# A change to a kernel

A Trainium2 kernel in Tile for eight cores. Each change is traced through the code before it is run; then its result is given, and at the end why.

## The inputs

From the reference program:

~~~python
kernel_name = 'mk_recurrent_d1_jaxref_r4_74a9dc'
~~~

The reference program's inputs, by name, type and shape, before any split over the cores:

~~~text
L0_attn_x: bfloat16 [8, 512, 256]
L0_attn_Wq: bfloat16 [256, 256]
L0_attn_bq: bfloat16 [256]
L0_attn_Wdown: bfloat16 [256, 64]
L0_attn_bdown: bfloat16 [64]
L0_attn_Wup: bfloat16 [64, 512]
L0_attn_bup: bfloat16 [512]
L0_attn_Wout: bfloat16 [256, 256]
L0_attn_bout: bfloat16 [256]
L0_ffn_W_qkv: bfloat16 [256, 768]
L0_ffn_b_qkv: bfloat16 [768]
L0_ffn_W_gate: bfloat16 [256, 8]
L0_ffn_b_gate: bfloat16 [8]
L0_ffn_W_experts: bfloat16 [8, 256, 256]
L0_ffn_b_experts: bfloat16 [8, 256]
~~~

## The kernel

This version passes the check below.

~~~python
import ml_dtypes
import numpy as np
import concourse.bass as bass
import concourse.tile as tile
from concourse import mybir
from concourse.libnrt import (
    PhysicalAddress,
    get_dma_mask_from_physical,
    logical_to_physical_core_id,
)
_N_CORES = 8
F32 = mybir.dt.float32
BF16 = mybir.dt.bfloat16
ACTF = mybir.ActivationFunctionType
ALU = mybir.AluOpType
AX = mybir.AxisListType
ENG = mybir.EngineType
T, D, H, HD, E, DL = 512, 256, 16, 16, 8, 64
NT = T // 128
NG = 4
def input_shard_spec():
    return {"L0_attn_x": (("core_a", "core_b", "hbm"), None, None)}
def _view(t, off, dims):
    b = t[:] if not isinstance(t, bass.AP) else t
    return bass.AP(b.tensor, b.offset + off, [b.ap[0], *[list(d) for d in dims]])
def _route(arm):
    base = arm.logical - arm.logical % 8
    phys = lambda r: logical_to_physical_core_id(base + r, arm.node_id_4, trn_type="TRN2")
    dst = phys(0)
    masks = [get_dma_mask_from_physical(phys(r), dst) for r in range(8)]
    return arm.logical % 8, masks, PhysicalAddress.from_phys(dst, node_id=arm.node_id_4)
def kernel(tc: tile.TileContext, ins: dict, outs: list) -> None:
    nc = tc.nc
    ins = {k: v[tuple(slice(None) for _ in v.shape)] for k, v in ins.items()}
    x_in = ins["L0_attn_x"][0]
    out = outs[0][:, :, :]
    ident_d = nc.inline_tensor(np.eye(128, dtype=np.float32).astype(ml_dtypes.bfloat16), name="ident_c")
    ind_d = nc.inline_tensor(np.repeat(np.eye(8, dtype=np.float32), 16, axis=0).astype(ml_dtypes.bfloat16), name="ind_c")
    with (
        tc.tile_pool(name="const", bufs=1) as cp,
        tc.tile_pool(name="work", bufs=2) as wp,
        tc.tile_pool(name="pp", bufs=4) as pp,
        tc.tile_pool(name="dram", bufs=1, space=bass.MemoryType.DRAM) as dp,
    ):
        recv = cp.tile([128, 8, NT, D], BF16, name="recv")
        with tc.collective(
            replica_groups=[list(range(8))], shared_outs=[recv[:]], sems=NT
        ) as cc:
            with tc.manual_schedule(engines={ENG.PE, ENG.SP}):
                _body(tc, nc, ins, x_in, out, ident_d, ind_d, cp, wp, pp, dp, recv, cc)
def _body(tc, nc, ins, x_in, out, ident_d, ind_d, cp, wp, pp, dp, recv, cc):
    pa = tc.tile_pool(name="pa", bufs=8, space=bass.MemoryType.PSUM)
    mp = pa.__enter__()
    x_sb = cp.tile([128, NT, D], BF16, name="x_sb")
    xv = x_in.rearrange("(t p) d -> p t d", p=128)
    nc.sync.dma_start(out=x_sb[:, 0:2, :], in_=xv[:, 0:2, :])
    nc.scalar.dma_start(out=x_sb[:, 2:4, :], in_=xv[:, 2:4, :])
    ident = cp.tile([128, 128], BF16, name="ident")
    nc.sync.dma_start(out=ident[:], in_=ident_d[:, :])
    wqkv = cp.tile([128, 2, 3 * D], BF16, name="wqkv")
    wqv = ins["L0_ffn_W_qkv"].rearrange("(k p) c -> p k c", p=128)
    nc.sync.dma_start(out=wqkv[:, 0, :], in_=wqv[:, 0, :])
    nc.scalar.dma_start(out=wqkv[:, 1, :], in_=wqv[:, 1, :])
    bqkv = cp.tile([1, 3 * D], BF16, name="bqkv")
    nc.scalar.dma_start(out=bqkv[:], in_=ins["L0_ffn_b_qkv"].unsqueeze(0))
    wg = cp.tile([128, 2, E], BF16, name="wg")
    nc.sync.dma_start(out=wg[:], in_=ins["L0_ffn_W_gate"].rearrange("(k p) c -> p k c", p=128))
    bg = cp.tile([128, E], BF16, name="bg")
    nc.sync.dma_start(out=bg[:], in_=ins["L0_ffn_b_gate"].unsqueeze(0).broadcast_to([128, E]))
    wdn = cp.tile([128, 2, DL], BF16, name="wdn")
    nc.sync.dma_start(out=wdn[:], in_=ins["L0_attn_Wdown"].rearrange("(k p) c -> p k c", p=128))
    bdn = cp.tile([1, DL], BF16, name="bdn")
    nc.sync.dma_start(out=bdn[:], in_=ins["L0_attn_bdown"].unsqueeze(0))
    wup = cp.tile([128, 2 * D], BF16, name="wup")
    nc.gpsimd.memset(wup[:], 0.0)
    nc.sync.dma_start(out=wup[0:DL, :], in_=ins["L0_attn_Wup"][:, :])
    nc.sync.dma_start(out=wup[DL:DL + 1, :], in_=ins["L0_attn_bup"].unsqueeze(0))
    wq = cp.tile([128, 2, D], BF16, name="wq")
    nc.sync.dma_start(out=wq[:], in_=ins["L0_attn_Wq"].rearrange("(k p) c -> p k c", p=128))
    bqb = cp.tile([128, D], BF16, name="bqb")
    nc.sync.dma_start(out=bqb[:], in_=ins["L0_attn_bq"].unsqueeze(0).broadcast_to([128, D]))
    we = cp.tile([128, 2, E, D], BF16, name="we")
    for k in range(2):
        nc.sync.dma_start(
            out=we[:, k, :, :],
            in_=ins["L0_ffn_W_experts"][:, k * 128:(k + 1) * 128, :].rearrange("e p f -> p e f"),
        )
    be = cp.tile([128, D], BF16, name="be")
    nc.gpsimd.memset(be[:], 0.0)
    nc.sync.dma_start(out=be[0:E, :], in_=ins["L0_ffn_b_experts"][:, :])
    nc.sync.dma_start(out=be[32:33, :], in_=ins["L0_ffn_b_qkv"][2 * D:3 * D].unsqueeze(0))
    wo = cp.tile([128, 2, D], BF16, name="wo")
    nc.sync.dma_start(out=wo[:], in_=ins["L0_attn_Wout"].rearrange("(k p) c -> p k c", p=128))
    bo = cp.tile([128, D], BF16, name="bo")
    nc.sync.dma_start(out=bo[:], in_=ins["L0_attn_bout"].unsqueeze(0).broadcast_to([128, D]))
    ones = cp.tile([1, 1], BF16, name="ones")
    nc.vector.memset(ones[:], 1.0)
    eps = cp.tile([128, 1], F32, name="eps")
    nc.vector.memset(eps[:], 1e-5)
    kbd = [cp.tile([128, T // 16, 128], BF16, name=f"kbd{i}") for i in range(2)]
    vbd = [cp.tile([128, T // 16, 128], BF16, name=f"vbd{i}") for i in range(2)]
    warm = cp.tile([128, 512], BF16, name="warm")
    nc.vector.memset(warm[:], 0.0)
    nc.vector.memset(kbd[0][:], 0.0)
    ind = cp.tile([128, 8], BF16, name="ind")
    nc.gpsimd.dma_start(out=ind[:], in_=ind_d[:, :])
    latT = cp.tile([128, T], BF16, name="latT")
    nc.gpsimd.memset(latT[DL:128, :], 0.0)
    nc.gpsimd.memset(latT[DL:DL + 1, :], 1.0)
    vF = cp.tile([128, NT, H, HD + 1], BF16, name="vF")
    nc.gpsimd.memset(vF[:, :, :, HD:HD + 1], 1.0)
    cT = cp.tile([128, T], BF16, name="cT")
    nc.gpsimd.memset(cT[:], 0.0)
    nc.gpsimd.memset(cT[32:33, :], 1.0)
    io = cp.tile([128, E], F32, name="io")
    for e in range(E):
        nc.gpsimd.memset(io[:, e:e + 1], float(e))
    for z in (vbd[0], kbd[1], vbd[1]):
        nc.gpsimd.memset(z[:], 0.0)
    wps = mp.tile([128, 512], F32, name="wps", tag="b")
    for _ in range(13):
        nc.tensor.matmul(wps[:], lhsT=warm[:, 0:128], rhs=warm[:], start=True, stop=True)
    st = cp.tile([128, NT, 6], F32, name="st")
    mv = cp.tile([128, NT, 2], F32, name="mv")
    sd = cp.tile([128, NT], F32, name="sd")
    rstd = cp.tile([128, NT], F32, name="rstd")
    xn = cp.tile([128, NT, D], BF16, name="xn")
    xnT = cp.tile([128, 2, T], BF16, name="xnT")
    nc.scalar.activation(out=sd[:, 0:1], in_=eps[:], func=ACTF.Sqrt)
    for hf in range(2):
        h2 = slice(2 * hf, 2 * hf + 2)
        for t in (2 * hf, 2 * hf + 1):
            nc.vector.bn_stats(out=st[:, t, :], in_=x_sb[:, t, :])
            nc.vector.bn_aggr(out=mv[:, t, :], in_=st[:, t, :])
        nc.scalar.activation(out=sd[:, h2], in_=mv[:, h2, 1], func=ACTF.Sqrt, bias=eps[:, 0:1])
    edum = cp.tile([128, 1], F32, name="edum")
    nc.scalar.activation(out=edum[:], in_=sd[:, 3:4], func=ACTF.Exp, scale=0.0)
    def ln(hf):
        h2 = slice(2 * hf, 2 * hf + 2)
        nc.vector.reciprocal(out=rstd[:, h2], in_=sd[:, h2])
        pt = mp.tile([128, 2, 512], BF16, name="pt", tag="b")
        for t in (2 * hf, 2 * hf + 1):
            nc.vector.tensor_scalar(
                out=xn[:, t, :], in0=x_sb[:, t, :], scalar1=mv[:, t, 0:1], scalar2=rstd[:, t:t + 1],
                op0=ALU.subtract, op1=ALU.mult,
            )
            for k in range(2):
                nc.tensor.transpose(
                    out=pt[:, k, (t % 2) * 128:(t % 2 + 1) * 128], in_=xn[:, t, k * 128:(k + 1) * 128],
                    identity=ident[:]
                )
        nc.vector.tensor_copy(out=xnT[:, :, hf * 256:hf * 256 + 256], in_=pt[:, :, 0:256])
    def head(g, j):
        o, b = divmod(g, 2)
        return 8 * b + 2 * j + o
    bF = cp.tile([128, 4], F32, name="bF")
    bd = cp.tile([DL, 1], F32, name="bd")
    def biases():
        pbq = mp.tile([128, 512], F32, name="pbq", tag="b")
        for b in range(2):
            for i in range(2):
                nc.tensor.matmul(pbq[:, 2 * b + i:2 * b + i + 1],
                                 lhsT=bqkv[0:1, i * D + 128 * b:i * D + 128 * b + 128], rhs=ones[0:1, 0:1],
                                 start=True, stop=True)
        nc.tensor.matmul(pbq[0:DL, 8:9], lhsT=bdn[0:1, :], rhs=ones[0:1, 0:1], start=True, stop=True)
        nc.vector.tensor_copy(out=bF[:], in_=pbq[:, 0:4])
        nc.vector.tensor_copy(out=bd[:], in_=pbq[0:DL, 8:9])
    qkF = [cp.tile([128, 2, T], BF16, name=f"qkF{g}") for g in range(NG)]
    def projF(b, lo, hi):
        cs = slice(lo, hi)
        for i in range(2):
            ps = mp.tile([128, 512], F32, name="ps", tag="b")
            for k in range(2):
                nc.tensor.matmul(ps[:, 0:hi - lo], lhsT=wqkv[:, k, i * D + 128 * b:i * D + 128 * b + 128],
                                 rhs=xnT[:, k, cs], start=(k == 0), stop=(k == 1))
            bias = bF[:, 2 * b + i:2 * b + i + 1]
            if i == 1:
                nc.scalar.activation(out=qkF[b][:, i, cs], in_=ps[:, 0:hi - lo], func=ACTF.Identity, bias=bias)
            else:
                nc.vector.tensor_scalar(out=qkF[b][:, i, cs], in0=ps[:, 0:hi - lo], scalar1=bias, scalar2=None,
                                        op0=ALU.add)
        if hi == T:
            nc.sync.dma_start(out=qkF[2 + b][0:112, :, :], in_=qkF[b][16:128, :, :])
    def projVF(t2):
        ps = mp.tile([128, 512], F32, name="ps", tag="b")
        for t in (2 * t2, 2 * t2 + 1):
            for k in range(2):
                nc.tensor.matmul(
                    ps[:, (t % 2) * D:(t % 2 + 1) * D], lhsT=xnT[:, k, t * 128:(t + 1) * 128],
                    rhs=wqkv[:, k, 2 * D:3 * D], start=(k == 0), stop=(k == 1),
                )
        nc.vector.tensor_copy(
            out=vF[:, 2 * t2:2 * t2 + 2, :, 0:HD], in_=ps[:].rearrange("p (t h d) -> p t h d", t=2, h=H)
        )
    moe_sb = cp.tile([128, NT, D], F32, name="moe_sb")
    s_sb = cp.tile([128, NT, D], F32, name="s_sb")
    acc = {}
    def scores(us, sc):
        for kt in range(NT):
            for i, (c, g, j) in enumerate(us):
                r = slice(32 * j, 32 * j + 16)
                nc.tensor.matmul(
                    sc[:, i, kt * 128:(kt + 1) * 128], lhsT=qkF[g][r, 1, kt * 128:(kt + 1) * 128],
                    rhs=qkF[g][r, 0, c * 128:(c + 1) * 128], start=True, stop=True,
                )
    def pvmul(us, p):
        for i, (c, g, j) in enumerate(us):
            if c not in acc:
                acc[c] = [accp.tile([128, H, HD + 1], F32, name="accF", tag="acc"), 0]
            a = acc[c][0]
            h = head(g, j)
            for kt in range(NT):
                nc.tensor.matmul(a[:, h, :], lhsT=p[:, i, kt * 128:(kt + 1) * 128], rhs=vF[:, kt, h, :],
                                 start=(kt == 0), stop=(kt == NT - 1))
            acc[c][1] += 1
            if acc[c][1] == H:
                fin1(c)
    zt = {}
    def fin1(c):
        a = acc[c][0]
        rec = wp.tile([128, H], F32, name="recF")
        nc.vector.reciprocal(out=rec[:], in_=a[:, :, HD])
        z = cp.tile([128, D], F32, name=f"z{c}")
        nc.vector.tensor_tensor(out=z[:].rearrange("p (h d) -> p h d", h=H), in0=a[:, :, 0:HD],
                                in1=rec[:].unsqueeze(2).broadcast_to([128, H, HD]), op=ALU.mult)
        zt[c] = z
    def fin2(c):
        z = zt[c]
        nc.vector.tensor_tensor(out=z[:], in0=z[:], in1=moe_sb[:, c, :], op=ALU.add)
        th = wp.tile([128, D], F32, name="th")
        nc.scalar.activation(out=th[:], in_=z[:], func=ACTF.Tanh, scale=0.5)
        u = wp.tile([128, D], F32, name="u")
        nc.vector.tensor_tensor(out=u[:], in0=z[:], in1=s_sb[:, c, :], op=ALU.mult)
        w = wp.tile([128, D], F32, name="w")
        nc.vector.scalar_tensor_tensor(out=w[:], in0=th[:], scalar=1.0, in1=u[:], op0=ALU.add, op1=ALU.mult)
        y = cp.tile([128, D], BF16, name=f"y{c}")
        nc.vector.tensor_tensor(out=y[:], in0=w[:], in1=x_sb[:, c, :], op=ALU.add)
        send(c, y)
    def send(c, y):
        for arm in tc.SwitchCoreId([ENG.Pool]):
            rank, masks, dst = _route(arm)
            cc.remote_dma(
                recv[:, rank, c, :], y[:], remote_sem=cc.sems[c], pid=dst.pnc, routing_id=dst.rid,
                dma_engine_mask=masks[rank],
            )
    def store(c):
        ov = out.rearrange("r (c p) d -> c p r d", p=128)
        for arm in tc.SwitchCoreId([ENG.Pool, ENG.SP]):
            rank, masks, dst = _route(arm)
            if rank == 0:
                cc.wait_inc(cc.sems[c], sum(m.bit_count() for m in masks), acquire=[recv[:, :, c, :]])
                nc.sync.dma_start(out=ov[c], in_=recv[:, :, c, :])
    NB = T // 8
    bo2 = cp.tile([128, D], F32, name="bo2")
    nc.gpsimd.tensor_scalar(out=bo2[:], in0=bo[:], scalar1=0.5, scalar2=None, op0=ALU.mult)
    qd = cp.tile([128, NT, HD, H], BF16, name="qd")
    kd = cp.tile([128, NT, HD, H], BF16, name="kd")
    vn = cp.tile([128, NT, H, HD], BF16, name="vn")
    qD = dp.tile([T, D], BF16, name="qD")
    kD = dp.tile([T, D], BF16, name="kD")
    vD = dp.tile([T, D], BF16, name="vD")
    oD = dp.tile([T, D], BF16, name="oD")
    dD = dp.tile([T, H], F32, name="dD")
    qx = [cp.tile([128, NB // 2, H], BF16, name=f"qx{i}") for i in range(2)]
    def lat(hf):
        cs = slice(hf * 256, hf * 256 + 256)
        pl = mp.tile([128, 512], F32, name="pl", tag="b")
        for k in range(2):
            nc.tensor.matmul(pl[0:DL, 0:256], lhsT=wdn[:, k, :], rhs=xnT[:, k, cs], start=(k == 0), stop=(k == 1))
        nc.vector.tensor_scalar(out=latT[0:DL, cs], in0=pl[0:DL, 0:256], scalar1=bd[:, 0:1], scalar2=None, op0=ALU.add)
    def L_proj(t):
        ts_ = slice(t * 128, (t + 1) * 128)
        pk = mp.tile([128, 512], F32, name="pk", tag="b")
        nc.tensor.matmul(pk[:], lhsT=latT[:, ts_], rhs=wup[:], start=True, stop=True)
        pkv = pk[:].rearrange("p (g d) -> p g d", g=H)
        nc.scalar.copy(out=kd[:, t, :, :], in_=pkv[:, :, 0:16].rearrange("p g d -> p d g"))
        nc.scalar.copy(out=vn[:, t, :, :], in_=pkv[:, :, 16:32])
        pq = mp.tile([128, 512], F32, name="pq", tag="b")
        for k in range(2):
            nc.tensor.matmul(pq[:, 0:D], lhsT=xnT[:, k, ts_], rhs=wq[:, k, :], start=(k == 0), stop=(k == 1))
        nc.vector.tensor_tensor(
            out=qd[:, t, :, :], in0=pq[:, 0:D].rearrange("p (h d) -> p d h", h=H),
            in1=bqb[:].rearrange("p (h d) -> p d h", h=H), op=ALU.add,
        )
    def L_shuffle(hf):
        rows, tt = slice(hf * 256, hf * 256 + 256), slice(2 * hf, 2 * hf + 2)
        n = slice(hf * (NB // 2), (hf + 1) * (NB // 2))
        for sb, dr in ((kd, kD), (qd, qD), (vn, vD)):
            nc.sync.dma_start(out=dr[rows, :].rearrange("(t p) c -> p t c", p=128),
                              in_=sb[:, tt, :, :].rearrange("p t a b -> p t (a b)"))
        for eng, dr, bd_ in ((nc.sync, kD, kbd), (nc.gpsimd, vD, vbd)):
            src = dr[rows, :].rearrange("(n t) (d g) -> t d n g", t=8, d=16)
            for t8 in range(8):
                eng.dma_start(out=bd_[hf][16 * t8:16 * t8 + 16, :, 16 * t8:16 * t8 + 16], in_=src[t8])
            if dr is kD:
                nc.sync.dma_start(out=qx[hf][:], in_=qD[rows, :].rearrange("(n t) (d h) -> (t d) n h", t=8, d=16))
    et, dn = {}, {}
    def L_scores(hf):
        ps = mp.tile([128, NB // 2, H], F32, name="psS", tag="b")
        for n in range(NB // 2):
            nc.tensor.matmul(ps[:, n, :], lhsT=kbd[hf][:, n, :], rhs=qx[hf][:, n, :], start=True, stop=True)
        et[hf] = wp.tile([128, NB // 2, H], BF16, name="et")
        nc.scalar.activation(out=et[hf][:], in_=ps[:], func=ACTF.Exp, scale=0.25)
    def L_den(hf):
        rows = slice(hf * 256, hf * 256 + 256)
        pd = mp.tile([128, NB // 2, H], F32, name="psD", tag="b")
        nc.tensor.matmul(pd[0:8].rearrange("p n h -> p (n h)"), lhsT=ind[:], rhs=et[hf][:].rearrange("p n h -> p (n h)"),
                         start=True, stop=True)
        dS = wp.tile([8, NB // 2, H], F32, name="dS")
        nc.vector.tensor_copy(out=dS[:], in_=pd[0:8])
        nc.sync.dma_start(out=dD[rows, :].rearrange("(n t) h -> t n h", t=8), in_=dS[:])
    def L_pv(hf):
        rows = slice(hf * 256, hf * 256 + 256)
        po = mp.tile([128, NB // 2, H], F32, name="psO", tag="b")
        for n in range(NB // 2):
            nc.tensor.matmul(po[:, n, :], lhsT=vbd[hf][:, n, :], rhs=et[hf][:, n, :], start=True, stop=True)
        oS = wp.tile([128, NB // 2, H], BF16, name="oS")
        nc.vector.tensor_copy(out=oS[:], in_=po[:])
        nc.sync.dma_start(out=oD[rows, :].rearrange("(n t) (d h) -> (t d) n h", t=8, d=16), in_=oS[:])
        dt_ = wp.tile([128, 2, H], F32, name="dt")
        nc.sync.dma_start(out=dt_[:], in_=dD[rows, :].rearrange("(t p) h -> p t h", p=128))
        ot = wp.tile([128, 2, HD, H], BF16, name="ot")
        nc.sync.dma_start(out=ot[:].rearrange("p t d h -> p t (d h)"), in_=oD[rows, :].rearrange("(t p) c -> p t c", p=128))
        dn[hf] = [dt_, ot]
    def L_tr(hf):
        dt_, ot = dn[hf]
        rc = wp.tile([128, 2, H], F32, name="rcL")
        nc.vector.reciprocal(out=rc[:], in_=dt_[:])
        o = wp.tile([128, 2, H, HD], BF16, name="oL")
        po = mp.tile([128, 2, 2, 256], BF16, name="po", tag="b")
        for i in range(2):
            nc.vector.tensor_tensor(out=o[:, i, :, :].rearrange("p h d -> p d h"), in0=ot[:, i, :, :],
                                    in1=rc[:, i, :].unsqueeze(1).broadcast_to([128, HD, H]), op=ALU.mult)
            for k in range(2):
                nc.tensor.transpose(out=po[:, i, k, 0:128], in_=_view(o, i * D + k * 128, [[1, 128]]), identity=ident[:])
        oT = wp.tile([128, 2, 2, 128], BF16, name="oT")
        nc.vector.tensor_copy(out=oT[:], in_=po[:, :, :, 0:128])
        dn[hf] = oT
    def L_out(hf):
        oT = dn[hf]
        pso = mp.tile([128, 2, D], F32, name="pso", tag="b")
        for i in range(2):
            for k in range(2):
                nc.tensor.matmul(pso[:, i, :], lhsT=oT[:, i, k, :], rhs=wo[:, k, :], start=(k == 0), stop=(k == 1))
        nc.vector.scalar_tensor_tensor(
            out=s_sb[:, 2 * hf:2 * hf + 2, :], in0=pso[:], scalar=0.5,
            in1=bo2[:].unsqueeze(1).broadcast_to([128, 2, D]), op0=ALU.mult, op1=ALU.add,
        )
    def gating1():
        pg = mp.tile([128, 512], F32, name="pg", tag="b")
        for t in range(NT):
            for k in range(2):
                nc.tensor.matmul(pg[:, t * E:(t + 1) * E], lhsT=xnT[:, k, t * 128:(t + 1) * 128],
                                 rhs=wg[:, k, :], start=(k == 0), stop=(k == 1))
        lg = cp.tile([128, NT, E], F32, name="lg")
        nc.vector.tensor_tensor(
            out=lg[:], in0=pg[:, 0:NT * E].rearrange("p (t e) -> p t e", t=NT),
            in1=bg[:].unsqueeze(1).broadcast_to([128, NT, E]), op=ALU.add,
        )
        m8 = cp.tile([128, NT, E], F32, name="m8")
        i8 = cp.tile([128, NT, E], mybir.dt.uint32, name="i8")
        for t in range(NT):
            nc.vector.max(out=m8[:, t, :], in_=lg[:, t, :])
            nc.vector.max_index(out=i8[:, t, :], in_max=m8[:, t, :], in_values=lg[:, t, :])
        idx = cp.tile([128, NT, 2], F32, name="idx")
        nc.vector.tensor_copy(out=idx[:], in_=i8[:, :, 0:2])
        dl = cp.tile([128, NT, E], F32, name="dl")
        nc.vector.tensor_tensor(out=dl[:], in0=lg[:], in1=m8[:, :, 0:1].broadcast_to([128, NT, E]), op=ALU.subtract)
        eg = cp.tile([128, NT, E], F32, name="eg")
        nc.scalar.activation(out=eg[:], in_=dl[:], func=ACTF.Exp)
        sg = cp.tile([128, NT], F32, name="sg")
        nc.vector.tensor_reduce(out=sg[:], in_=eg[:], axis=AX.X, op=ALU.add)
        rg = cp.tile([128, NT], F32, name="rg")
        nc.vector.reciprocal(out=rg[:], in_=sg[:])
        mk = cp.tile([128, NT, 2, E], F32, name="mk")
        iob = io[:].unsqueeze(1).broadcast_to([128, NT, E])
        for i in range(2):
            nc.vector.tensor_tensor(out=mk[:, :, i, :], in0=iob, in1=idx[:, :, i:i + 1].broadcast_to([128, NT, E]),
                                    op=ALU.is_equal)
        nc.gpsimd.tensor_tensor(out=mk[:, :, 0, :], in0=mk[:, :, 0, :], in1=mk[:, :, 1, :], op=ALU.add)
        nc.gpsimd.tensor_tensor(out=eg[:], in0=eg[:], in1=rg[:].unsqueeze(2).broadcast_to([128, NT, E]), op=ALU.mult)
        cb = cp.tile([128, NT, E], BF16, name="cb")
        nc.gpsimd.tensor_tensor(out=cb[:], in0=eg[:], in1=mk[:, :, 0, :], op=ALU.mult)
        return cb
    def gating2(cb):
        pc = mp.tile([128, 1024], BF16, name="pc", tag="b")
        for t in range(NT):
            nc.tensor.transpose(out=pc[0:E, t * 128:(t + 1) * 128], in_=cb[:, t, :], identity=ident[:])
        nc.vector.tensor_copy(out=cT[0:E, :], in_=pc[0:E, 0:T])
        cd = dp.tile([E, T], BF16, name="cd")
        nc.sync.dma_start(out=cd[:], in_=cT[0:E, :])
        cbc = cp.tile([128, E, T], BF16, name="cbc")
        nc.sync.dma_start(out=cbc[:], in_=cd[:].unsqueeze(0).broadcast_to([128, E, T]))
        return cT, cbc
    st_moe = {}
    def moe_xs(e0):
        cT, cbc = st_moe["c"]
        if e0 == 0:
            st_moe["xs"] = cp.tile([128, E, 2, T], BF16, name="xs")
        xs = st_moe["xs"]
        for e in (e0, e0 + 1):
            nc.vector.tensor_tensor(
                out=xs[:, e, :, :], in0=xnT[:], in1=cbc[:, e, :].unsqueeze(1).broadcast_to([128, 2, T]), op=ALU.mult
            )
    def moe_mm(t, part):
        cT, xs = st_moe["c"][0], st_moe["xs"]
        ts_ = slice(t * 128, (t + 1) * 128)
        if part == 0:
            st_moe[t] = mp.tile([128, 512], F32, name="pm", tag="b")
            nc.tensor.matmul(st_moe[t][:, 0:D], lhsT=cT[:, ts_], rhs=be[:], start=True, stop=False)
        pm = st_moe[t]
        for e in range(4 * part, 4 * part + 4):
            for k in range(2):
                nc.tensor.matmul(pm[:, 0:D], lhsT=xs[:, e, k, ts_], rhs=we[:, k, e, :],
                                 start=False, stop=(e == E - 1 and k == 1))
        if part == 1:
            nc.vector.tensor_copy(out=moe_sb[:, t, :], in_=pm[:, 0:D])
    for _ in range(1):
        ln(0)
        ln(1)
        biases()
        projF(0, 0, 256)
        lat(0)
        projF(0, 256, T)
        cb = gating1()
        L_proj(0)
        lat(1)
        L_proj(1)
        L_shuffle(0)
        projF(1, 0, T)
        projVF(0)
        st_moe["c"] = gating2(cb)
        L_proj(2)
        L_proj(3)
        L_shuffle(1)
        projVF(1)
    pa.__exit__(None, None, None)
    with (
        tc.tile_pool(name="sc", bufs=2, space=bass.MemoryType.PSUM, reuse_waits="tile") as scp,
        tc.tile_pool(name="acc", bufs=1, space=bass.MemoryType.PSUM, reuse_waits="tile") as accp,
        tc.tile_pool(name="misc", bufs=1, space=bass.MemoryType.PSUM, reuse_waits="tile") as mp,
    ):
        units = [(c, g, j) for c in range(NT) for g in range(NG) for j in range(4)]
        groups = [units[0:2]] + [units[i:i + 3] for i in range(2, 62, 3)] + [units[62:64]]
        bg = {}
        def at(i, *fns):
            bg.setdefault(i, []).extend(fns)
        for i in range(4):
            at(i, lambda i=i: moe_xs(2 * i))
        at(3, lambda: L_scores(0))
        at(4, lambda: L_den(0))
        at(5, lambda: L_pv(0))
        at(6, lambda: moe_mm(0, 0))
        at(7, lambda: moe_mm(0, 1))
        at(8, lambda: L_scores(1))
        at(9, lambda: L_den(1))
        at(10, lambda: L_pv(1))
        at(11, lambda: moe_mm(1, 0))
        at(12, lambda: moe_mm(1, 1))
        at(13, lambda: L_tr(0))
        at(14, lambda: L_out(0), lambda: fin2(0), lambda: fin2(1), lambda: store(0), lambda: store(1))
        at(15, lambda: moe_mm(2, 0))
        at(16, lambda: moe_mm(2, 1))
        at(17, lambda: L_tr(1))
        at(18, lambda: L_out(1))
        at(19, lambda: moe_mm(3, 0), lambda: fin2(2), lambda: store(2))
        at(20, lambda: moe_mm(3, 1))
        n = len(groups)
        sct, pt = {}, {}
        def sc_(i):
            sct[i] = scp.tile([128, 3, T], F32, name="scores", tag="sc")
            scores(groups[i], sct[i])
        sc_(0)
        for i in range(n):
            m = len(groups[i])
            pt[i] = pp.tile([128, 3, T], BF16, name="p")
            nc.scalar.activation(out=pt[i][:, 0:m, :], in_=sct[i][:, 0:m, :], func=ACTF.Exp, scale=0.25)
            if i + 1 < n:
                sc_(i + 1)
            for fn in bg.get(i, ()):
                fn()
            if i:
                pvmul(groups[i - 1], pt[i - 1])
        pvmul(groups[n - 1], pt[n - 1])
        fin2(3)
        store(3)
~~~

## The check

Each version is built for the chip and then run in the instruction-level simulator with its race detector on. The run must end, and the outputs must be finite and agree with the reference within bounds. A version can fail by a data race, a semaphore race, a deadlock, NaN or inf, wrong values, a read of memory that it has not written, or a refusal by the build. The simulator fills memory that was never written with NaN and refuses most reads of bytes that still belong to an earlier tile. Tile gives a tile its slot at its first write; tiles of one tag take their slots in the order in which the code first writes them, while other ready work may be reordered; a deadlock over slots is found when the kernel is built.

## Change 1, to the kernel above

~~~diff
--- before.py
+++ after.py
@@ -44,7 +44,7 @@
     ):
         recv = cp.tile([128, 8, NT, D], BF16, name="recv")
         with tc.collective(
-            replica_groups=[list(range(8))], shared_outs=[recv[:]], sems=NT
+            replica_groups=[list(range(8))], shared_outs=[recv[:]], sems=NT + 1
         ) as cc:
             with tc.manual_schedule(engines={ENG.PE, ENG.SP}):
                 _body(tc, nc, ins, x_in, out, ident_d, ind_d, cp, wp, pp, dp, recv, cc)
@@ -118,7 +118,7 @@
     for z in (vbd[0], kbd[1], vbd[1]):
         nc.gpsimd.memset(z[:], 0.0)
     wps = mp.tile([128, 512], F32, name="wps", tag="b")
-    for _ in range(13):
+    for _ in range(10):
         nc.tensor.matmul(wps[:], lhsT=warm[:, 0:128], rhs=warm[:], start=True, stop=True)
     st = cp.tile([128, NT, 6], F32, name="st")
     mv = cp.tile([128, NT, 2], F32, name="mv")
@@ -213,43 +213,59 @@
                 nc.tensor.matmul(a[:, h, :], lhsT=p[:, i, kt * 128:(kt + 1) * 128], rhs=vF[:, kt, h, :],
                                  start=(kt == 0), stop=(kt == NT - 1))
             acc[c][1] += 1
-            if acc[c][1] == H:
-                fin1(c)
-    zt = {}
-    def fin1(c):
-        a = acc[c][0]
-        rec = wp.tile([128, H], F32, name="recF")
-        nc.vector.reciprocal(out=rec[:], in_=a[:, :, HD])
-        z = cp.tile([128, D], F32, name=f"z{c}")
-        nc.vector.tensor_tensor(out=z[:].rearrange("p (h d) -> p h d", h=H), in0=a[:, :, 0:HD],
-                                in1=rec[:].unsqueeze(2).broadcast_to([128, H, HD]), op=ALU.mult)
-        zt[c] = z
-    def fin2(c):
-        z = zt[c]
-        nc.vector.tensor_tensor(out=z[:], in0=z[:], in1=moe_sb[:, c, :], op=ALU.add)
+            if c < NT - 1:
+                if acc[c][1] == H:
+                    fin1(c, 0, H)
+            elif acc[c][1] == H // 2:
+                fin1(c, 0, H // 2)
+                fin2(c, 0, H // 2)
+                store(c, 0, H // 2)
+            elif acc[c][1] == H:
+                fin1(c, H // 2, H)
+                fin2(c, H // 2, H)
+                store(c, H // 2, H)
+    zs = [cp.tile([128, D], F32, name=f"z{c}") for c in range(NT)]
+    ys = [cp.tile([128, D], BF16, name=f"y{c}") for c in range(NT)]
+    def fin1(c, h0, h1):
+        with tc.high_priority():
+            a = acc[c][0]
+            n = h1 - h0
+            rec = wp.tile([128, H], F32, name="recF")
+            nc.vector.reciprocal(out=rec[:, 0:n], in_=a[:, h0:h1, HD])
+            nc.vector.tensor_tensor(
+                out=zs[c][:, h0 * HD:h1 * HD].rearrange("p (h d) -> p h d", h=n), in0=a[:, h0:h1, 0:HD],
+                in1=rec[:, 0:n].unsqueeze(2).broadcast_to([128, n, HD]), op=ALU.mult,
+            )
+    def fin2(c, h0=0, h1=H):
+        cs = slice(h0 * HD, h1 * HD)
+        n = (h1 - h0) * HD
+        z, y = zs[c][:, cs], ys[c][:, cs]
+        nc.vector.tensor_tensor(out=z, in0=z, in1=moe_sb[:, c, cs], op=ALU.add)
         th = wp.tile([128, D], F32, name="th")
-        nc.scalar.activation(out=th[:], in_=z[:], func=ACTF.Tanh, scale=0.5)
+        nc.scalar.activation(out=th[:, 0:n], in_=z, func=ACTF.Tanh, scale=0.5)
         u = wp.tile([128, D], F32, name="u")
-        nc.vector.tensor_tensor(out=u[:], in0=z[:], in1=s_sb[:, c, :], op=ALU.mult)
+        nc.vector.tensor_tensor(out=u[:, 0:n], in0=z, in1=s_sb[:, c, cs], op=ALU.mult)
         w = wp.tile([128, D], F32, name="w")
-        nc.vector.scalar_tensor_tensor(out=w[:], in0=th[:], scalar=1.0, in1=u[:], op0=ALU.add, op1=ALU.mult)
-        y = cp.tile([128, D], BF16, name=f"y{c}")
-        nc.vector.tensor_tensor(out=y[:], in0=w[:], in1=x_sb[:, c, :], op=ALU.add)
-        send(c, y)
-    def send(c, y):
+        nc.vector.scalar_tensor_tensor(out=w[:, 0:n], in0=th[:, 0:n], scalar=1.0, in1=u[:, 0:n], op0=ALU.add, op1=ALU.mult)
+        nc.vector.tensor_tensor(out=y, in0=w[:, 0:n], in1=x_sb[:, c, cs], op=ALU.add)
+        send(c, cs)
+    def sem_of(c, cs):
+        return cc.sems[c + (cs.start > 0)]
+    def send(c, cs):
         for arm in tc.SwitchCoreId([ENG.Pool]):
             rank, masks, dst = _route(arm)
             cc.remote_dma(
-                recv[:, rank, c, :], y[:], remote_sem=cc.sems[c], pid=dst.pnc, routing_id=dst.rid,
+                recv[:, rank, c, cs], ys[c][:, cs], remote_sem=sem_of(c, cs), pid=dst.pnc, routing_id=dst.rid,
                 dma_engine_mask=masks[rank],
             )
-    def store(c):
+    def store(c, h0=0, h1=H):
+        cs = slice(h0 * HD, h1 * HD)
         ov = out.rearrange("r (c p) d -> c p r d", p=128)
         for arm in tc.SwitchCoreId([ENG.Pool, ENG.SP]):
             rank, masks, dst = _route(arm)
             if rank == 0:
-                cc.wait_inc(cc.sems[c], sum(m.bit_count() for m in masks), acquire=[recv[:, :, c, :]])
-                nc.sync.dma_start(out=ov[c], in_=recv[:, :, c, :])
+                cc.wait_inc(sem_of(c, cs), sum(m.bit_count() for m in masks), acquire=[recv[:, :, c, cs]])
+                nc.sync.dma_start(out=ov[c][:, :, cs], in_=recv[:, :, c, cs])
     NB = T // 8
     bo2 = cp.tile([128, D], F32, name="bo2")
     nc.gpsimd.tensor_scalar(out=bo2[:], in0=bo[:], scalar1=0.5, scalar2=None, op0=ALU.mult)
@@ -295,27 +311,24 @@
             if dr is kD:
                 nc.sync.dma_start(out=qx[hf][:], in_=qD[rows, :].rearrange("(n t) (d h) -> (t d) n h", t=8, d=16))
     et, dn = {}, {}
-    def L_scores(hf):
-        ps = mp.tile([128, NB // 2, H], F32, name="psS", tag="b")
+    def L_scores(hf, sc):
         for n in range(NB // 2):
-            nc.tensor.matmul(ps[:, n, :], lhsT=kbd[hf][:, n, :], rhs=qx[hf][:, n, :], start=True, stop=True)
+            nc.tensor.matmul(sc[:, 0, n * H:(n + 1) * H], lhsT=kbd[hf][:, n, :], rhs=qx[hf][:, n, :], start=True, stop=True)
+    def L_exp(hf, sc):
         et[hf] = wp.tile([128, NB // 2, H], BF16, name="et")
-        nc.scalar.activation(out=et[hf][:], in_=ps[:], func=ACTF.Exp, scale=0.25)
-    def L_den(hf):
+        nc.scalar.activation(out=et[hf][:].rearrange("p n h -> p (n h)"), in_=sc[:, 0, :], func=ACTF.Exp, scale=0.25)
+    def L_pv(hf, sc):
+        nc.tensor.matmul(sc[0:8, 1, :], lhsT=ind[:], rhs=et[hf][:].rearrange("p n h -> p (n h)"), start=True, stop=True)
+        for n in range(NB // 2):
+            nc.tensor.matmul(sc[:, 0, n * H:(n + 1) * H], lhsT=vbd[hf][:, n, :], rhs=et[hf][:, n, :], start=True, stop=True)
+    def L_ev(hf, sc):
         rows = slice(hf * 256, hf * 256 + 256)
-        pd = mp.tile([128, NB // 2, H], F32, name="psD", tag="b")
-        nc.tensor.matmul(pd[0:8].rearrange("p n h -> p (n h)"), lhsT=ind[:], rhs=et[hf][:].rearrange("p n h -> p (n h)"),
-                         start=True, stop=True)
         dS = wp.tile([8, NB // 2, H], F32, name="dS")
-        nc.vector.tensor_copy(out=dS[:], in_=pd[0:8])
+        nc.scalar.copy(out=dS[:].rearrange("p n h -> p (n h)"), in_=sc[0:8, 1, :])
+        oS = wp.tile([128, NB // 2, H], BF16, name="oS")
+        with tc.high_priority():
+            nc.vector.tensor_copy(out=oS[:].rearrange("p n h -> p (n h)"), in_=sc[:, 0, :])
         nc.sync.dma_start(out=dD[rows, :].rearrange("(n t) h -> t n h", t=8), in_=dS[:])
-    def L_pv(hf):
-        rows = slice(hf * 256, hf * 256 + 256)
-        po = mp.tile([128, NB // 2, H], F32, name="psO", tag="b")
-        for n in range(NB // 2):
-            nc.tensor.matmul(po[:, n, :], lhsT=vbd[hf][:, n, :], rhs=et[hf][:, n, :], start=True, stop=True)
-        oS = wp.tile([128, NB // 2, H], BF16, name="oS")
-        nc.vector.tensor_copy(out=oS[:], in_=po[:])
         nc.sync.dma_start(out=oD[rows, :].rearrange("(n t) (d h) -> (t d) n h", t=8, d=16), in_=oS[:])
         dt_ = wp.tile([128, 2, H], F32, name="dt")
         nc.sync.dma_start(out=dt_[:], in_=dD[rows, :].rearrange("(t p) h -> p t h", p=128))
@@ -377,10 +390,10 @@
         for i in range(2):
             nc.vector.tensor_tensor(out=mk[:, :, i, :], in0=iob, in1=idx[:, :, i:i + 1].broadcast_to([128, NT, E]),
                                     op=ALU.is_equal)
-        nc.gpsimd.tensor_tensor(out=mk[:, :, 0, :], in0=mk[:, :, 0, :], in1=mk[:, :, 1, :], op=ALU.add)
-        nc.gpsimd.tensor_tensor(out=eg[:], in0=eg[:], in1=rg[:].unsqueeze(2).broadcast_to([128, NT, E]), op=ALU.mult)
+        nc.vector.tensor_tensor(out=mk[:, :, 0, :], in0=mk[:, :, 0, :], in1=mk[:, :, 1, :], op=ALU.add)
+        nc.vector.tensor_tensor(out=eg[:], in0=eg[:], in1=rg[:].unsqueeze(2).broadcast_to([128, NT, E]), op=ALU.mult)
         cb = cp.tile([128, NT, E], BF16, name="cb")
-        nc.gpsimd.tensor_tensor(out=cb[:], in0=eg[:], in1=mk[:, :, 0, :], op=ALU.mult)
+        nc.vector.tensor_tensor(out=cb[:], in0=eg[:], in1=mk[:, :, 0, :], op=ALU.mult)
         return cb
     def gating2(cb):
         pc = mp.tile([128, 1024], BF16, name="pc", tag="b")
@@ -440,47 +453,50 @@
         tc.tile_pool(name="acc", bufs=1, space=bass.MemoryType.PSUM, reuse_waits="tile") as accp,
         tc.tile_pool(name="misc", bufs=1, space=bass.MemoryType.PSUM, reuse_waits="tile") as mp,
     ):
-        units = [(c, g, j) for c in range(NT) for g in range(NG) for j in range(4)]
+        units = [(c, g, j) for c in range(NT) for g in ((0, 1, 2, 3) if c < NT - 1 else (0, 2, 1, 3)) for j in range(4)]
         groups = [units[0:2]] + [units[i:i + 3] for i in range(2, 62, 3)] + [units[62:64]]
+        items = [("F", u) for u in groups]
+        for pos, it in ((5, ("A", 0)), (8, ("B", 0)), (11, ("A", 1)), (14, ("B", 1))):
+            items.insert(pos, it)
         bg = {}
         def at(i, *fns):
             bg.setdefault(i, []).extend(fns)
         for i in range(4):
             at(i, lambda i=i: moe_xs(2 * i))
-        at(3, lambda: L_scores(0))
-        at(4, lambda: L_den(0))
-        at(5, lambda: L_pv(0))
         at(6, lambda: moe_mm(0, 0))
         at(7, lambda: moe_mm(0, 1))
-        at(8, lambda: L_scores(1))
-        at(9, lambda: L_den(1))
-        at(10, lambda: L_pv(1))
-        at(11, lambda: moe_mm(1, 0))
-        at(12, lambda: moe_mm(1, 1))
-        at(13, lambda: L_tr(0))
-        at(14, lambda: L_out(0), lambda: fin2(0), lambda: fin2(1), lambda: store(0), lambda: store(1))
-        at(15, lambda: moe_mm(2, 0))
-        at(16, lambda: moe_mm(2, 1))
-        at(17, lambda: L_tr(1))
-        at(18, lambda: L_out(1))
-        at(19, lambda: moe_mm(3, 0), lambda: fin2(2), lambda: store(2))
-        at(20, lambda: moe_mm(3, 1))
-        n = len(groups)
+        at(9, lambda: moe_mm(1, 0))
+        at(10, lambda: moe_mm(1, 1))
+        at(12, lambda: moe_mm(2, 0))
+        at(13, lambda: moe_mm(2, 1))
+        at(15, lambda: L_tr(0))
+        at(16, lambda: L_out(0), lambda: fin2(0), lambda: fin2(1), lambda: store(0), lambda: store(1))
+        at(17, lambda: moe_mm(3, 0))
+        at(18, lambda: moe_mm(3, 1))
+        at(19, lambda: L_tr(1))
+        at(20, lambda: L_out(1))
+        at(21, lambda: fin2(2), lambda: store(2))
+        n = len(items)
         sct, pt = {}, {}
-        def sc_(i):
+        def mm(i):
+            kind, u = items[i]
             sct[i] = scp.tile([128, 3, T], F32, name="scores", tag="sc")
-            scores(groups[i], sct[i])
-        sc_(0)
+            {"F": scores, "A": L_scores, "B": L_pv}[kind](u, sct[i])
+        def act(i):
+            kind, u = items[i]
+            if kind == "F":
+                m = len(u)
+                pt[i] = pp.tile([128, 3, T], BF16, name="p")
+                nc.scalar.activation(out=pt[i][:, 0:m, :], in_=sct[i][:, 0:m, :], func=ACTF.Exp, scale=0.25)
+            else:
+                (L_exp if kind == "A" else L_ev)(u, sct[i])
+        mm(0)
         for i in range(n):
-            m = len(groups[i])
-            pt[i] = pp.tile([128, 3, T], BF16, name="p")
-            nc.scalar.activation(out=pt[i][:, 0:m, :], in_=sct[i][:, 0:m, :], func=ACTF.Exp, scale=0.25)
+            act(i)
             if i + 1 < n:
-                sc_(i + 1)
+                mm(i + 1)
             for fn in bg.get(i, ()):
                 fn()
-            if i:
-                pvmul(groups[i - 1], pt[i - 1])
-        pvmul(groups[n - 1], pt[n - 1])
-        fin2(3)
-        store(3)
+            if i and items[i - 1][0] == "F":
+                pvmul(items[i - 1][1], pt[i - 1])
+        pvmul(items[n - 1][1], pt[n - 1])
~~~

### Trace

1. The hunks, in order.
 - `sems=NT + 1`: 5 semaphores where there were 4.
 - `range(10)`: three fewer warm-up matmuls into `wps`.
 - `pvmul`, `fin1`, `fin2`, `send`, `store`: chunk 3 is finished in two column halves. `z` and `y` become the lists `zs` and `ys`, made up front. `sem_of` picks semaphore 4 for the second half.
 - `L_scores`, `L_exp`, `L_pv`, `L_ev`: these use the `sc` PSUM tiles in place of the `misc` tag `b`. `L_den` is folded into `L_pv` and `L_ev`.
 - `gating1`: three operations move from GpSimd to VectorE.
 - Main loop: `items` holds 22 "F" groups with four A/B items inserted. The `bg` positions are renumbered, and chunk 3 takes the `g` order (0, 2, 1, 3).

2. Warm-up and gating. `wps` is written by each matmul with `start=True` and is never read, so the count affects only time. `mk`, `eg`, `rg` and `cb` are SBUF tiles, legal for VectorE, and `mk`, `eg` and `rg` are each written earlier in `gating1`. Tile tracks the dependences, so this closes.

3. Semaphores. For c = 0, 1, 2, `cs.start` is 0 and the index is c. For c = 3 the halves have `cs` 0:128 and 128:256, giving indices 3 and 4. Each semaphore gets one send per rank, and rank 0 waits for `sum(m.bit_count() for m in masks)`, as before per send. Five semaphores cover indices 0 to 4. Could the two halves fill each other's count? No: `c + (cs.start > 0)` separates them.

4. Chunk 3 head order. `head(g, j)` is `8 * b + 2 * j + o`. For g = 0 it gives 0, 2, 4, 6; for g = 2 (o = 1, b = 0) it gives 1, 3, 5, 7. So the first eight units of chunk 3 are heads 0 to 7, and `fin1(3, 0, 8)` reads exactly those. Heads 8 to 15 come from g = 1 and 3.
 Does a later `start=True` in the same bank spoil heads 0 to 7? The Trainium skill's PSUM page says `first_mm` clears bits and not data, and each head's four-matmul accumulation is consecutive, so the values stay. The VectorE read against later PE writes to that bank is a same-tensor pair of two engines, which Tile serializes. This closes.

5. PSUM space. `scores` is [128, 3, 512] F32, 6144 bytes or 3 banks; two slots take 6 banks. `acc` is 16*17*4 = 1088 bytes, 1 bank. `misc` takes 1 bank. The total is 8.
 In the A items, 32 blocks of 16 columns fill `sc[:, 0, :]` completely, and `L_exp` reads those 512. In the B items, `sc[0:8, 1, :]` is one matmul with 512 output columns, in its own bank, and is read back on 8 partitions. VectorE and ScalarE read PSUM here and write SBUF, which is legal. No bytes are read that the matmuls did not write.

6. Items by index. Inserting at 5, 8, 11 and 14 gives: items 0-4 = groups 0-4; 5 = A0; 6, 7 = groups 5, 6; 8 = B0; 9, 10 = groups 7, 8; 11 = A1; 12, 13 = groups 9, 10; 14 = B1; and from 15 on item k + 4 = group k, up to item 25 = group 21.
 The A/B data order: `mm(5)` is traced at i = 4, and `act(5)` writes `et[0]`. `mm(8)` at i = 7 reads `et[0]`; `act(8)` makes `dn[0]`; `L_tr(0)` at 15 follows. For half 1: `act(11)`, `mm(14)` at i = 13, `act(14)`, `L_tr(1)` at 19. All producers precede their readers.

7. Slots of tag `sc`. At i, `act(i)` reads slot i mod 2 and `mm(i + 1)` writes the other, whose earlier reader was `act(i - 1)`. For the B item, `L_ev` reads `sct[8]` at i = 8 before `mm(10)` takes that slot at i = 9. No cycle appears.

8. The finishing calls against the items. Group k (k from 1 to 20) holds units 3k-1, 3k, 3k+1. The loop body traces `act(i)`, `mm(i + 1)`, then the `bg` functions of i, then `pvmul(items[i - 1][1], pt[i - 1])`.
 - Chunk 0 ends at unit 15: group 5 (14-16), item 6, `pvmul` at i = 7. `fin2(0)` is at 16, later.
 - Chunk 1 ends at unit 31: group 10 (29-31), item 13, `pvmul` at i = 14. `fin2(1)` is at 16, later.
 - Chunk 2 ends at unit 47: group 16 (47-49), item 20, `pvmul` at i = 21. `fin2(2)` is also at 21.
 Which of the two is traced first at i = 21?

9. At i = 21, `for fn in bg.get(i, ()): fn()` stands before `pvmul(items[i - 1][1], pt[i - 1])`. So `fin2(2)` and `store(2)` are traced first. At that point `acc[2][1]` is 15, because units 32 to 46 are done and 47 is not. `fin1(2, 0, H)` runs only inside the following `pvmul`, when the count reaches 16.
 Does anything else write `zs[2]` earlier? `zs` is only allocated by `cp.tile(...)`; its writers are `fin1` and `fin2` itself. The first access is `nc.vector.tensor_tensor(out=z, in0=z, in1=moe_sb[:, c, cs], op=ALU.add)`, which reads `zs[2]` before any write.
 Could Tile reorder `fin1(2)` ahead through `high_priority()`? Dependences follow the traced order, and a write of `zs[2]` traced after that read is held behind it. So the order is fixed.
 The old code placed `fin2(2)` at 19 with its `pvmul` at 17. There a Python lookup `zt[c]` would have raised had it been early; the preallocated `zs` removes that guard.

10. Chunk 3 for completeness. Unit 55 is the last of group 18 (53-55), item 22, `pvmul` at i = 23. `moe_mm(3, 1)` at 18 and `L_out(1)` at 20 precede it, so `moe_sb[:, 3]` and `s_sb[:, 3]` are written. The second half ends in the last `pvmul` after the loop. This part is in order.

11. Weighing. The semaphores, banks, head halves and A/B pipeline hold. One fault is certain on every schedule: `fin2(2)` consumes `zs[2]`, a tile nobody has written, because four inserted items push chunk 2's last `pvmul` to i = 21, after that iteration's background calls. The first thing met is a read of unwritten bytes. If it were not refused as such, the bytes would hold the NaN fill, so NaN is the second reading. The forecast is failure by a read of never-written memory.

Verdict before the run: it reads memory that it has not written, or goes out of bounds (chance of passing: 3 in 100).

### Result

The version read memory that it had not written, or went out of bounds.

~~~text
concourse.bass_interp.WorkerFailure: Worker process crashed during simulation: 1 (exit code 1), 2 (exit code 1), 3 (exit code 1), 4 (exit code 1), 5 (exit code 1), 6 (exit code 1), 7 (exit code 1), 8 (exit code 1)
Worker 1 raised RuntimeError: Attempt to read data for sbuf tensor z2_224 (id: 51) accessed memory that's uninitialized
(The other workers' errors are in this exception's `raised`, and on stderr.)
~~~

## Trying a fix

Steps 8 and 9 found it: worker 1's tile `z2_224` is `zs[2]`, read by the `fin2(2)` of `at(21, ...)` ahead of `fin1(2, 0, H)`. The repair must trace both calls after that `pvmul`; position 22 does so and leaves the loop order alone.

~~~diff
--- before.py
+++ after.py
@@ -476,5 +476,5 @@
         at(19, lambda: L_tr(1))
         at(20, lambda: L_out(1))
-        at(21, lambda: fin2(2), lambda: store(2))
+        at(22, lambda: fin2(2), lambda: store(2))
         n = len(items)
         sct, pt = {}, {}
~~~

At i = 22 `fin1(2, 0, H)` has been traced, as have `moe_mm(2, 1)` and `L_out(1)`, so every operand of `fin2(2)` is written. With 26 items the position exists, and `store(2)` still precedes the first half of chunk 3, sent and stored at i = 23. No tile is added. The remaining risk is a second fault in the two-half finish, the fifth semaphore or the shared `sc` slots, which the crash could have hidden; none is visible. Chance of passing: 90 in 100.

The patched version passed the check.

The run confirms the patched order and, with it, the two-half finish, the fifth semaphore and the shared `sc` slots in the simulator; none of these was run alone, and the patched version was not run on a chip. The patch cures the fault and keeps the rest of the change. It gives up one position: chunk 2's finish is traced an iteration later. Calling `fin2(2)` and `store(2)` inside `pvmul` after `fin1` should also serve, since `moe_mm(2, 1)` and `L_out(1)` are traced by then (not run).

## Why change 1 failed

The rule: Tile keeps conflicting accesses in the order in which they are traced, so a read traced before the write gets the old bytes, and the check refuses most reads of bytes never written. Before the change, `fin2(2)` stood two iterations after the `pvmul` that finished its chunk, so the write was traced first.

A chip would be harmed too: `fin2(2)` would compute chunk 2 from leftover SBUF bytes and send the result to rank 0 (not run).

The trace in hindsight. The forecast was right, and steps 8 and 9 decided it; both hold. Step 7 holds for the A and B items too, since their reader is `L_exp` or `L_ev` inside `act`.

To carry over. When items are inserted into a software-pipelined loop, recompute for each background call the iteration in which each of its inputs is written. Where the call and the write fall in one iteration, check which of the two is traced first. A tile allocated up front no longer fails at a missing dictionary entry.
